# A change to a kernel

A Trainium2 kernel in raw Bass. Each change is traced through the code before it is run; then its result is given, and at the end why.

## The inputs

The reference program's inputs, by name, type and shape:

~~~text
x: float32 [8, 256, 512]
ctx_2048: float32 [8, 256, 512]
mask_BxS2_ff1: float32 [8, 256]
L0_xattn_Wq: float32 [512, 512]
L0_xattn_bq: float32 [512]
L0_xattn_Wk: float32 [512, 512]
L0_xattn_bk: float32 [512]
L0_xattn_Wv: float32 [512, 512]
L0_xattn_bv: float32 [512]
L0_xattn_Wqf: float32 [64, 32]
L0_xattn_Wkf: float32 [64, 32]
L0_xattn_Wo: float32 [512, 512]
L0_xattn_bo: float32 [512]
L0_ffn_w_gate: float32 [2048, 512]
L0_ffn_w_up: float32 [2048, 512]
L0_ffn_w_down: float32 [512, 2048]
L0_ffn_subln_weight: float32 [2048]
~~~

## The kernel

This version passes the check below. Parts that the changes do not touch are left out, as marked.

~~~python
# ... lines 1 to 55 stand in the diff
    F32, F32R, BF16 = mybir.dt.float32, mybir.dt.float32r, mybir.dt.bfloat16
    AF, AX = mybir.ActivationFunctionType, mybir.AxisListType
    KB = 1024
    with ExitStack() as stack:
        size = nc.sbuf_bytes_remaining // 32 * 32 - 32
        base = (nc.sbuf_base + 31) // 32 * 32
        def at(name, offset, shape, dt):
            return nc.alloc_sbuf_tensor_at(name, shape, dt, offset=base + offset)
        o_small, o_wkf, o_wqf, o_bv, o_bo, o_ones, o_sc = 0, 640, 2688, 3712, 5760, 7808, 8320
        o_wa, o_wb, o_wc = 10 * KB, 26 * KB, 42 * KB
# ... lines 66 to 68 left out
        o_x = size - 32 * KB
        o_x -= o_x % 32
        sm = at("sm", o_small, [128, 152], F32)
        ident, bq_c, bk_c, mask_c = sm[:, 0:128], sm[:, 128:132], sm[:, 132:136], sm[:, 136:152]
        wkf_r, wkf_l, wkf_h = at("wkf_r", o_wkf, [128, 256], F32), at("wkf_l", o_wkf, [128, 256], F32R), at("wkf_h", o_wkf + KB, [128, 256], F32R)
        wqf_r, wqf_l, wqf_h = at("wqf_r", o_wqf, [128, 128], F32), at("wqf_l", o_wqf, [128, 128], F32R), at("wqf_h", o_wqf + 512, [128, 128], F32R)
        bv_b, bo_b = at("bv_b", o_bv, [128, 512], F32), at("bo_b", o_bo, [128, 512], F32)
        ones = at("ones", o_ones, [128, 128], F32)
        sc = at("sc", o_sc, [128, 256], F32)
        def weight(name, offset):
            return (at(name + "_r", offset, [128, 4, 512], F32), at(name + "_l", offset, [128, 4, 512], F32R),
                    at(name + "_h", offset + 8 * KB, [128, 4, 512], F32R))
        wk_r, wk_l, wk_h = weight("wk", o_wa)
        wo_r, wo_l, wo_h = weight("wo", o_wa)
        wv_r, wv_l, wv_h = weight("wv", o_wb)
        wq_r, wq_l, wq_h = weight("wq", o_wc)
        wg_q = at("wg_q", o_f, [128, 4, 2048], BF16)
        wu_q = at("wu_q", o_f + 16 * KB, [128, 4, 2048], BF16)
        wd_q = at("wd_q", o_f + 32 * KB, [128, 4, 2048], BF16)
# ... lines 88 to 94 left out
        c_r = [at(f"c_r{i}", o_c + 4 * KB * i, [128, 4, 256], F32) for i in range(3)]
# ... lines 96 to 99 left out
        kp = at("kp", o_c + 28 * KB, [128, 2, 1024], F32)
# ... lines 101 to 105 left out
        x1 = [at(f"x1_{t}", o_x + 2 * KB * xslot(t), [128, 512], F32) for t in range(NT)]
        xqT = [at(f"xqT{t}", o_c + KB * t, [128, 4, 128], BF16) for t in range(NT)]
        xn = [at(f"xn{i}", o_ft + 2 * KB * i, [128, 512], F32) for i in range(3)]
        xnT_h, xnT_l = at("xnT_h", o_ft + 6 * KB, [128, 4, 256], F32R), at("xnT_l", o_ft + 10 * KB, [128, 4, 256], F32R)
        qT_h, qT_l = at("qT_h", o_wb, [128, 4, 256], F32R), at("qT_l", o_wb + 4 * KB, [128, 4, 256], F32R)
        qp = at("qp", o_wb + 8 * KB, [128, 8, 256], F32)
        oT_h, oT_l = at("oT_h", o_c + 16 * KB, [128, 4, 256], F32R), at("oT_l", o_c + 20 * KB, [128, 4, 256], F32R)
        on = at("on", o_c + 24 * KB, [128, 2, 16, 32], F32)
        x2 = [at(f"x2_{i}", o_c + 28 * KB + 2 * KB * i, [128, 512], F32) for i in range(2)]
        xb = [at(f"xb{i}", o_c + 32 * KB + KB * i, [128, 512], BF16) for i in range(2)]
        assert o_c + 34 * KB <= o_x
        g_b = at("g_b", o_wc, [128, 2048], F32)
        y = [at(f"y{i}", o_wc + 8 * KB + 4 * KB * i, [128, 2048], BF16) for i in range(2)]
        a = [at(f"a{i}", o_kv + 8 * KB * i, [128, 2048], F32) for i in range(2)]
        z = [at(f"z{i}", o_wb + 8 * KB * i, [128, 2048], F32) for i in range(2)]
# ... lines 121 to 127 stand in the diff
        def col(i, n=1):
            return sc[:, i:i + n]
        P = Plan()
# ... lines 131 to 137 stand in the diff
                seq += [("K", (b, 0), 2.62), ("K", (b, 1), 2.62), ("KV", b - 1, 1.76)]
            if b in WSB:
                seq += [("WS", WSB.index(b), 0.2)]
            seq += [("V", (b, 0), 2.6), ("V", (b, 1), 2.6)]
            if b == B - 1:
# ... lines 143 to 146 left out
        for b in range(B):
# ... lines 148 to 154 left out
            if nxt:
                seq += [("QF", (b + 1, 1), 1.3)]
                if b + 2 < B:
                    seq += [("TX", (b + 2, 0), 0.3), ("TX", (b + 2, 1), 0.3)]
                seq += [("QKV", (b + 1, 0), 0.9), ("QKV", (b + 1, 1), 0.9)]
# ... lines 160 to 168 stand in the diff
            now += dur
            end[name, key] = now
        order = [(n, k) for n, k, _ in seq]
        def three(e, ps, sh, sl, mh, ml, first, last):
            e.matmul(ps, sh, mh, start=first, stop=False, skip_group_check=True)
            e.matmul(ps, sh, ml, start=False, stop=False, skip_group_check=True)
            return e.matmul(ps, sl, mh, start=False, stop=last, skip_group_check=True)
# ... lines 176 to 190 stand in the diff
        def V(b, t):
            def run(e):
                for k in range(4):
# ... lines 194 to 200 stand in the diff
                wait += [("w_red", WSB.index(b))]
            return wait, run
        def Pk(b, u):
            t, j = u // 2, u % 2
            pb = bank[(4, 5, 2, 3)[u]]
            def run(e):
                for m in (2 * j, 2 * j + 1):
                    ins = three(e, pb[:, (m % 2) * 256:(m % 2) * 256 + 256], kT_h[:, m, t * 128:t * 128 + 128],
                                kT_l[:, m, t * 128:t * 128 + 128], wkf_h[:, :], wkf_l[:, :], True, True)
                return ins
            wait = [("kT_lo", (b, 2 * j)), ("kT_lo", (b, 2 * j + 1)), ("wkf_lo", 0)]
            if u >= 2:
                wait += [("v", (b, u - 2))]
            elif b:
                wait += [("kp", (b - 1, u))]
            return wait, run
        def KV(b):
            def run(e):
                for p in range(8):
                    for t in range(2):
# ... lines 221 to 236 stand in the diff
                    for t in range(2):
                        o = (k % 2) * 256 + t * 128
                        ins = e.transpose(bank[6 + h][:, o:o + 128], xn[(2 * b + t) % 3][:, k * 128:k * 128 + 128], ident)
# ... lines 240 to 248 stand in the diff
        def Q(b, j):
            def run(e):
                for m in (2 * j, 2 * j + 1):
# ... lines 252 to 259 stand in the diff
                    m = 2 * gr + i
                    for sw, mv in ((wqf_h, qT_h), (wqf_h, qT_l), (wqf_l, qT_h)):
                        for par in range(2):
                            r = slice(64 * par, 64 * par + 64)
                            ins = e.matmul(bank[2 + par][:, i * 256:i * 256 + 256], sw[r, :], mv[r, m, :],
                                           start=sw is wqf_h and mv is qT_h, stop=sw is wqf_l, skip_group_check=True)
                return ins
            wait = [("qT_lo", (b, 2 * gr)), ("qT_lo", (b, 2 * gr + 1)), ("wqf_lo", 0)]
            if gr:
                wait += [("qp", (b, 0, 0)), ("qp", (b, 0, 1))]
            elif b:
                wait += [("on", (b - 1, 0, 1)), ("on", (b - 1, 1, 1))]
            else:
                wait += [("kp", (7, 2)), ("kp", (7, 3))]
            return wait, run
        def QKV(b, h):
            def run(e):
                for t in range(2):
                    for p in range(4 * h, 4 * h + 4):
# ... lines 279 to 285 stand in the diff
        def TO(b, h):
            def run(e):
                for k in (2 * h, 2 * h + 1):
                    for t in range(2):
                        o = (k % 2) * 256 + t * 128
                        ins = e.transpose(bank[6 + h][:, o:o + 128], on[:, t, 4 * k:4 * k + 4, :], ident)
                return ins
            wait = [("on", (b, 0, h)), ("on", (b, 1, h))]
            wait += [("xnT_lo", (min(b + 1, 7), h))]
            if b == 7:
                wait += [("oT_lo", (6, h))]
            return wait, run
        def O(b, t):
            def run(e):
                for k in range(4):
# ... lines 301 to 307 stand in the diff
            def run(e):
                for k in range(4):
# ... lines 310 to 328 stand in the diff
        for name, key in order:
            if name == "K" and key[0] == 0:
                continue
            wait, run = units[name](*key) if isinstance(key, tuple) else units[name](key)
            add("tensor", go[name, key], wait, (name, key), run)
        for k in range(4):
            def first(e, k=k):
# ... lines 336 to 342 stand in the diff
        add("gpsimd", -9, [], ("sc_k", 0), lambda e: e.memset(col(c_m05), -0.5))
        add("gpsimd", -9, [], ("sc_k", 1), lambda e: e.memset(col(c_m1, 1), -1.0))
        add("gpsimd", -9, [], ("sc_k", 2), lambda e: e.memset(col(c_magic), MAGIC))
        add("gpsimd", -1, [], ("ones", 0), lambda e: e.memset(ones[:, :], 1.0 / (NI * H)))
# ... lines 347 to 356 stand in the diff
        load("sync", -9.6, "wvl", 0, [], wv_r[:, :, :], wv)
        load("sync", -9.5, "wkfl", 0, [], wkf_r[:, :], wkf)
# ... lines 359 to 365 stand in the diff
        load("sync", end["K", (7, 1)], "wol", 0, [("K", (7, 1))], wo_r[:, :, :], wo)
        def split(tick, name, key, wait, r, h, l, eng="vector", dt=0.6):
            add("scalar", tick, wait, (name + "_hi", key), lambda e: e.activation(h, r, AF.Identity))
            add(eng, tick + dt, [(name + "_hi", key)], (name + "_lo", key), lambda e: e.tensor_tensor(l, r, f32(h), ALU.subtract))
        for k in range(4):
# ... lines 371 to 373 left out
            split(80.0 + 3 * k, "wq", k, [("wql", 0)], wq_r[:, k, :], wq_h[:, k, :], wq_l[:, k, :])
            split(end["V", (7, 1)] + 2 * k, "wo", k, [("wol", 0)], wo_r[:, k, :], wo_h[:, k, :], wo_l[:, k, :])
        split(13.0, "wkf", 0, [("wkfl", 0)], wkf_r[:, :], wkf_h[:, :], wkf_l[:, :])
        split(24.0, "wqf", 0, [("wqfl", 0)], wqf_r[:, :], wqf_h[:, :], wqf_l[:, :])
        for b in range(B):
# ... lines 379 to 397 stand in the diff
                add("vector", end["V", (b, t)] + 0.1, w, ("v", (b, t)),
                    lambda e, t=t: e.tensor_tensor(vm[:, t, :, 0:32], bank[2 + t][:, :].rearrange("p (h d) -> p h d", h=16),
                                                   bv_b[:, :].rearrange("p (h d) -> p h d", h=16), ALU.add))
            for u in range(4):
                t, j = u // 2, u % 2
                w = [("P", (b, u)), ("small", 0)] + ([("KV", b - 1)] if b else [])
                add("vector", end["P", (b, u)] + 0.1, w, ("kp", (b, u)),
                    lambda e, b=b, t=t, j=j, u=u: e.tensor_scalar(kp[:, t, j * 512:j * 512 + 512], bank[(4, 5, 2, 3)[u]][:, :], 0.0,
                                                                  mask_c[:, 2 * b + t:2 * b + t + 1], ALU.max, ALU.mult))
            for q, (eng, name) in enumerate((("scalar", "kv_a"), ("vector", "kv_v"))):
                for h in range(2):
# ... lines 409 to 421 stand in the diff
                abs_before = [("w_abs", (i, c - 1))] if c else ([("w_abs", (i - 1, 7))] if i else [])
                add("scalar", t0 + 1.3 * c, [("wf%d_%d" % (i, c // 2), 0)] + abs_before, ("w_abs", (i, c)),
                    lambda e, rc=rc, i=i, c=c: e.activation(junk[:, :], rc, AF.Abs, accum_out=col(c_asum + 8 * i + c)))
            tw = end["WS", i]
            add("vector", tw + 0.1, [("WS", i)], ("w_red", i),
                lambda e, i=i: e.tensor_reduce(col(c_mean + i), bank[3][:, 0:8], AX.X, ALU.add))
            add("gpsimd", tw + 0.2, [("w_red", i)], ("w_mean", i),
                lambda e, i=i: e.tensor_scalar(col(c_mean + i), col(c_mean + i), 1e-5, None, ALU.max))
            add("gpsimd", tw + 0.3, [("w_mean", i), ("sc_k", 1)], ("w_s", i),
                lambda e, i=i: e.tensor_tensor(col(c_sw + i), col(c_mean + i), col(c_m1), ALU.pow))
            for c in range(8):
# ... lines 433 to 443 stand in the diff
                    lambda e, fc=fc: e.tensor_scalar(fc, fc, -1.0, None, ALU.max))
        ring = lambda t: c_ring + 16 * (t % 4)
        per_tok = c_ring + 64
        for t in range(NT):
# ... lines 448 to 456 stand in the diff
            st, mv, rs = sc[:, s0:s0 + 6], sc[:, s0 + 6:s0 + 8], sc[:, s0 + 8:s0 + 9]
            tl = tx - 6 + 1.5 * tt
            add("vector", tl, [("xl%d" % t, 0)] + ([("xn", t - 4)] if t >= 4 else []), ("ln1", (t, 0)), lambda e, t=t, st=st: e.bn_stats(st, x1[t][:, :]))
            add("vector", tl + 0.7, [("ln1", (t, 0))], ("ln1", (t, 1)), lambda e, mv=mv, st=st: e.bn_aggr(mv, st))
            add("gpsimd", tl + 0.8, [("ln1", (t, 1))], ("ln1v", t), lambda e, mv=mv, rs=rs: e.tensor_scalar(rs, mv[:, 1:2], 1e-5, None, ALU.add))
# ... lines 462 to 470 stand in the diff
                lambda e, t=t: e.tensor_tensor(x1[t][:, :], x1[t][:, :], bo_b[:, :], ALU.add))
        for b in range(B):
            for h in range(2):
# ... lines 474 to 500 stand in the diff
            for h in range(2):
                for t in range(2):
                    ps = bank[(4, 2)[h] + t][:, 0:264].rearrange("p (n c) -> p n c", c=33)
                    i = 2 * h + t
                    dn = sc[:, per_tok + 8 * i:per_tok + 8 * i + 8]
                    t0 = end["QKV", (b, h)] + 0.1 + 0.7 * t
                    prev = [("on", (b - 1, t, h))] if b else []
# ... lines 508 to 514 stand in the diff
            for tt in range(2):
                t = 2 * b + tt
                t0 = end["O", (b, tt)]
                add("vector", t0 + 0.1, [("O", (b, tt)), ("xbo", t)], ("x1", t),
                    lambda e, t=t, tt=tt: e.tensor_tensor(x1[t][:, :], bank[4 + tt][:, :], x1[t][:, :], ALU.add))
                s0 = c_ring + 96 + 16 * (t % 2)
                st, mv, rs, mx = sc[:, s0:s0 + 6], sc[:, s0 + 6:s0 + 8], sc[:, s0 + 8:s0 + 9], sc[:, s0 + 9:s0 + 10]
                iv, s1, u1 = sc[:, s0 + 10:s0 + 11], sc[:, s0 + 11:s0 + 12], sc[:, s0 + 12:s0 + 13]
                cgu = sc[:, c_ring + 128 + t:c_ring + 129 + t]
# ... lines 524 to 530 left out
                add("vector", t0 + 2.8, [("x2", t)] + ([("cgu", t - 2)] if t >= 2 else []), ("mx2", t),
                    lambda e, t=t, mx=mx: e.tensor_reduce(mx, x2[t % 2][:, :], AX.X, ALU.max, apply_absolute_value=True))
                add("gpsimd", t0 + 3.5, [("mx2", t)], ("mx2c", t), lambda e, mx=mx: e.tensor_scalar(mx, mx, 1e-5, None, ALU.max))
                add("gpsimd", t0 + 3.6, [("mx2c", t)] + ([("xt", t - 2)] if t >= 2 else []), ("iv2", t), lambda e, mx=mx, iv=iv: e.tensor_tensor(iv, mx, col(c_m1), ALU.pow))
                add("gpsimd", t0 + 3.7, [("iv2", t)], ("s2", t), lambda e, iv=iv, s1=s1: e.tensor_scalar(s1, iv, 127.0, None, ALU.mult))
# ... lines 536 to 551 stand in the diff
                n = 4 * t + c
# ... lines 553 to 596 stand in the diff
        @block.sync
        def _(e):
            P.emit("sync", e, sems)
            for i in range(4):
                e.wait_ge(sems["st%d" % i], P.count["st%d" % i])
        @block.scalar
        def _(e):
            P.emit("scalar", e, sems)
        @block.vector
        def _(e):
            P.emit("vector", e, sems)
        @block.gpsimd
        def _(e):
            P.emit("gpsimd", e, sems)
        @block.tensor
        def _(e):
            P.emit("tensor", e, sems)
def kernel(**inputs):
# ... lines 615 to 631 left out
    small = np.concatenate([np.eye(128, dtype=np.float32), arr("L0_xattn_bq").reshape(4, 128).T,
# ... lines 633 to 635 left out
        "wk": tiled(arr("L0_xattn_Wk")), "wv": tiled(arr("L0_xattn_Wv")),
# ... lines 637 to 650 left out
~~~

## The check

Each version is built for the chip and then run in the instruction-level simulator with its race detector on. The run must end, and the outputs must be finite and agree with the reference within bounds. A version can fail by a data race, a semaphore race, a deadlock, NaN or inf, wrong values, a read of memory that it has not written, or a refusal by the build. The simulator fills memory that was never written with NaN and refuses most reads of bytes that still belong to an earlier tile. The race detector takes semaphore waits and drains, with what follows from them, as order. Queue order serves between TensorE's matmuls and transposes, except in the row-tile case below; on another engine it does not order a compute instruction's write after an earlier compute instruction's read, whatever the distance. It also counts as data races, when nothing orders them, two engines on one PSUM bank and 32-partition quadrant, reads included; two matmuls from different row tiles of one tiling mode into one bank and quadrant; and two Pool instructions in which different Q7 cores both read or both write the same 16 partitions, the cores being counted from each operand's start partition. A wait on an engine's compute instruction covers its earlier compute instructions. Most reads of SBUF or PSUM bytes last written under another tensor's name are refused, padding included.

## Change 1, to the kernel above

~~~diff
--- before.py
+++ after.py
@@ -1,55 +1,81 @@
 B, S, H, NH, HD, FD, NI = 8, 256, 512, 16, 32, 64, 2048
 NT = 16
 MAGIC = 12582912.0
+WINDOW = {"sync": 4, "scalar": 60, "vector": 60, "gpsimd": 60, "tensor": 3}
+COST = dict(
+    K0=1.3, K=2.6, V=2.6, P=0.65, KV=1.76, WS=0.1, TX=0.43, Q=2.6, QF=1.31, QKV=0.88, TO=0.43, O=2.6, GU=1.73, D=3.46,
+    c0_hi=0.3, wk_hi=0.52, wv_hi=0.52, wq_hi=0.52, wo_hi=0.52, wkf_hi=0.3, wqf_hi=0.2, c_hi=0.52,
+    c0_lo=0.33, wk_lo=0.6, wv_lo=0.6, wq_lo=0.6, wo_lo=0.6, wkf_lo=0.33, wqf_lo=0.2, c_lo=1.23,
+    kT_hi=0.36, kT_lo=0.4, v=0.6, kp=0.66, kv_a=0.16, kv_v=0.2,
+    w_abs=1.04, w_red=0.07, w_mean=0.18, w_s=0.46, w_t=1.13, w_t1=0.6, w_q=0.33, wcc=0.33,
+    ln1=0.34, ln1v=0.18, ln1r=0.46, xn=0.33, xbo=1.22, xnT_hi=0.48, xnT_lo=0.6, qT_hi=0.36, qT_lo=0.4, qp=0.48,
+    den=0.07, rec=0.12, on=0.34, oT_hi=0.48, oT_lo=0.6, x1=0.6,
+    ln2=0.34, ln2v=0.18, ln2r=0.46, x2=0.33, mx2=0.6, mx2c=0.18, iv2=0.46, s2=0.18, u2=0.18, u3=0.33, cgu=0.15, xt=0.71, xbt=0.33,
+    r1=0.48, r2=0.52, a=0.6, ssq=0.61, z=0.6, zg=1.23, mx=0.6, sst=0.07, mxt=0.07, p1=0.1, p3=0.46, p4=0.1,
+    pA=0.1, pI=0.1, pS=0.1, pD=0.1, cgu1=0.15, cgu2=0.18, yt0=1.04, yt=0.6, res=0.66, sc_k=0.05, ones=0.14, vones=0.06, kv0=3.6,
+)
 class Plan:
     def __init__(self):
         self.lists = {e: [] for e in ("sync", "scalar", "vector", "gpsimd", "tensor")}
         self.n = 0
-    def add(self, engine, tick, wait, event, fn, by=1):
-        self.lists[engine].append((tick, self.n, wait, event, fn, by))
+    def add(self, engine, tick, wait, event, fn, by=1, cost=None):
+        if cost is None:
+            cost = COST[event[0]]
+        self.lists[engine].append((tick, self.n, wait, event, fn, by, cost))
         self.n += 1
+    def order(self):
+        left = {e: sorted(ops, key=lambda o: o[:2]) for e, ops in self.lists.items()}
+        free = {e: 0.0 for e in left}
+        when, wire = {}, 0.0
+        self.lists = {e: [] for e in left}
+        while any(left.values()):
+            best = None
+            for e, ops in left.items():
+                pick = None
+                for i, op in enumerate(ops[:WINDOW[e]]):
+                    if all(w in when for w in op[2]):
+                        start = max([free[e]] + [when[w] for w in op[2]])
+                        if pick is None or start < pick[0] - 1e-9:
+                            pick = (start, i)
+                        if start <= free[e]:
+                            break
+                if pick and (best is None or pick[0] < best[0]):
+                    best = (pick[0], e, pick[1])
+            if best is None:
+                raise AssertionError({e: (o[0][3], [w for w in o[0][2] if w not in when]) for e, o in left.items() if o})
+            start, e, i = best
+            op = left[e].pop(i)
+            self.lists[e].append(op)
+            if op[5] == 16:
+                wire = max(wire, start + 1.3) + op[6]
+                free[e], when[op[3]] = start + 0.5, wire + 1.0
+            else:
+                free[e] = start + op[6]
+                when[op[3]] = free[e] + 0.1
     def number(self):
         value, owner, count = {}, {}, {}
         for engine, ops in self.lists.items():
-            ops.sort(key=lambda o: (o[0], o[1]))
-            for _, _, _, event, _, by in ops:
-                if event is None:
-                    continue
+            for _, _, _, event, _, by, _ in ops:
                 name = event[0]
                 assert owner.setdefault(name, engine) == engine, name
                 assert event not in value, event
                 count[name] = count.get(name, 0) + by
                 value[event] = count[name]
         self.value, self.count = value, count
-        at = {e: 0 for e in self.lists}
-        done, moved = {}, True
-        while moved:
-            moved = False
-            for e, ops in self.lists.items():
-                while at[e] < len(ops):
-                    _, _, wait, event, _, _ = ops[at[e]]
-                    if any(done.get(w[0], 0) < value[w] for w in wait):
-                        break
-                    if event is not None:
-                        done[event[0]] = value[event]
-                    at[e] += 1
-                    moved = True
-        for e, ops in self.lists.items():
-            if at[e] < len(ops):
-                missing = [w for w in ops[at[e]][2] if done.get(w[0], 0) < value[w]]
-                raise AssertionError(f"{e} stops before {ops[at[e]][3]}: {missing}")
     def emit(self, name, engine, sems):
         seen = {}
-        for _, _, wait, event, fn, by in self.lists[name]:
+        for _, _, wait, event, fn, by, _ in self.lists[name]:
+            need = {}
             for w in wait:
-                v = self.value[w]
-                if seen.get(w[0], 0) < v:
-                    engine.wait_ge(sems[w[0]], v)
-                    seen[w[0]] = v
+                need[w[0]] = max(need.get(w[0], 0), self.value[w])
+            for producer, v in need.items():
+                if seen.get(producer, 0) < v:
+                    engine.wait_ge(sems[producer], v)
+                    seen[producer] = v
             ins = fn(engine)
-            if event is not None:
-                ins.then_inc(sems[event[0]], by)
+            ins.then_inc(sems[event[0]], by)
 def build(nc, ctxT, x, wk, wv, wq, wo, wg, wu, wd, small, wkf, wqf, bv, bo, g, out):
+    import numpy as np
     from contextlib import ExitStack
     from concourse import mybir
     from concourse.alu_op_type import AluOpType as ALU
@@ -121,7 +147,7 @@
         r1 = [at(f"r1_{i}", o_ft + 2 * KB * i, [128, 512], F32) for i in range(3)]
         r2 = [at(f"r2_{i}", o_ft + 2 * KB * (3 + i), [128, 512], F32) for i in range(3)]
         junk2 = at("junk2", o_ft + 12 * KB, [128, 2048], BF16)
-        yT = [at(f"yT{i}", o_wa + 4 * KB * i, [128, 16, 128], BF16) for i in range(3)]
+        yT = [at(f"yT{i}", o_wa + 4 * KB * i, [128, 16, 128], BF16) for i in range(4)]
         bank = [stack.enter_context(nc.psum_tensor(f"bank{i}", [128, 512], F32)) for i in range(8)]
         c_m05, c_m1, c_magic, c_asum, c_mean, c_sw, c_wc = 0, 1, 2, 4, 28, 32, 36
         c_ring = 40
@@ -131,7 +157,7 @@
         add = P.add
         def f32(ap):
             return ap.bitcast(F32)
-        WSB = (1, 3, 6)
+        WSB, LAG = (1, 3, 6), 3
         seq = [("K", (0, 0), 3.5), ("K", (0, 1), 3.5)]
         for b in range(B):
             if b:
@@ -160,9 +186,9 @@
         seq += [("GU", (0, 2), 1.73), ("GU", (0, 3), 1.73)]
         for t in range(1, NT):
             seq += [("GU", (t, c), 1.73) for c in range(4)]
-            if t >= 2:
-                seq += [("D", t - 2, 3.46)]
-        seq += [("D", NT - 2, 3.46), ("D", NT - 1, 3.46)]
+            if t >= LAG:
+                seq += [("D", t - LAG, 3.46)]
+        seq += [("D", t, 3.46) for t in range(NT - LAG, NT)]
         go, end, now = {}, {}, 6.0
         for name, key, dur in seq:
             go[name, key] = now
@@ -176,15 +202,25 @@
         def project(e, ps, k, m, wh, wl, ah, al):
             return three(e, ps, wh[:, k, m * 128:m * 128 + 128], wl[:, k, m * 128:m * 128 + 128],
                          ah[:, k, :], al[:, k, :], k == 0, k == 3)
+        def every(name, *keys):
+            return [(name, k) for k in keys]
+        def pair(name, b):
+            return every(name, (b, 0), (b, 1))
+        def quad(name, b):
+            return every(name, (b, 0), (b, 1), (b, 2), (b, 3))
         def c_lo(b):
-            return ("c_lo", (b, 3)) if b else ("c0_lo", 3)
+            return every("c_lo", (b, 1), (b, 3)) if b else every("c0_lo", 0, 1, 2, 3)
+        def kvs(b):
+            return pair("kv_a", b) + pair("kv_v", b)
+        def ternary(i):
+            return every("w_q", *((i, c) for c in range(8)))
         def K(b, j):
             def run(e):
                 for m in (2 * j, 2 * j + 1):
                     for k in range(4):
                         ins = project(e, bank[j][:, (m % 2) * 256:(m % 2) * 256 + 256], k, m, wk_h, wk_l, c_h[b % 2], c_l[b % 3])
                 return ins
-            wait = [c_lo(b)]
+            wait = c_lo(b) + (every("wk_lo", 0, 1, 2, 3))
             if b:
                 wait += [("kT_lo", (b - 1, 2 * j)), ("kT_lo", (b - 1, 2 * j + 1))]
             return wait, run
@@ -194,7 +230,7 @@
                     ins = three(e, bank[2 + t][:, :], c_h[b % 2][:, k, t * 128:t * 128 + 128], c_l[b % 3][:, k, t * 128:t * 128 + 128],
                                 wv_h[:, k, :], wv_l[:, k, :], k == 0, k == 3)
                 return ins
-            wait = [c_lo(b), ("wv_lo", 3)]
+            wait = c_lo(b) + every("wv_lo", 0, 1, 2, 3)
             if b:
                 wait += [("kp", (b - 1, 2 + t))]
             if t == 1 and b in WSB:
@@ -221,16 +257,16 @@
                         ins = e.matmul(bank[6 + p // 4][:, (p % 4) * 66:(p % 4) * 66 + 66], kp[:, t, p * 128:p * 128 + 128],
                                        vm[:, t, 2 * p:2 * p + 2, :], start=t == 0, stop=t == 1)
                 return ins
-            wait = [("kp", (b, 3)), ("v", (b, 1)), ("vones", 0)]
+            wait = quad("kp", b) + pair("v", b) + [("vones", 0)]
             if b == 7:
                 wait += [("xnT_lo", (0, 0)), ("xnT_lo", (0, 1))]
             if b:
-                wait += [("kv_a", b - 1), ("kv_v", b - 1)]
+                wait += kvs(b - 1)
             return wait, run
         def WS(i):
             def run(e):
                 return e.matmul(bank[3][:, 0:8], ones[:, :], col(c_asum + 8 * i, 8), start=True, stop=True)
-            return [("w_abs", (i, 7)), ("ones", 0), ("kp", (WSB[i] - 1, 3))], run
+            return every("w_abs", *((i, c) for c in range(8))) + [("ones", 0), ("kp", (WSB[i] - 1, 3))], run
         def TX(b, h):
             def run(e):
                 for k in (2 * h, 2 * h + 1):
@@ -240,9 +276,9 @@
                 return ins
             wait = [("xn", 2 * b), ("xn", 2 * b + 1), ("small", 0)]
             if b == 0:
-                wait += [("kv_a", 6), ("kv_v", 6)]
+                wait += kvs(6)
             elif b == 1:
-                wait += [("kv_a", 7), ("kv_v", 7)]
+                wait += kvs(7)
             else:
                 wait += [("oT_lo", (b - 2, h))]
             return wait, run
@@ -252,8 +288,8 @@
                     for k in range(4):
                         ins = project(e, bank[j][:, (m % 2) * 256:(m % 2) * 256 + 256], k, m, wq_h, wq_l, xnT_h, xnT_l)
                 return ins
-            prev = [("qT_lo", (b - 1, 2 * j + 1))] if b else [("kT_lo", (7, 2 * j + 1))]
-            return [("xnT_lo", (b, 0)), ("xnT_lo", (b, 1)), ("wq_lo", 3)] + prev, run
+            prev = every("qT_lo" if b else "kT_lo", *(((b - 1) if b else 7, m) for m in (2 * j, 2 * j + 1)))
+            return pair("xnT_lo", b) + every("wq_lo", 0, 1, 2, 3) + prev, run
         def QF(b, gr):
             def run(e):
                 for i in range(2):
@@ -279,7 +315,7 @@
                         ins = e.matmul(bank[(4, 2)[h] + t][:, (p % 4) * 66:(p % 4) * 66 + 66], qp[:, p, t * 128:t * 128 + 128],
                                        kv[b][:, p, :], start=True, stop=True)
                 return ins
-            wait = [("qp", (b, h, 0)), ("qp", (b, h, 1)), ("kv_a", b), ("kv_v", b), ("kv0", 0)]
+            wait = [("qp", (b, h, 0)), ("qp", (b, h, 1)), ("kv0", 0)] + kvs(b)
             if h == 0:
                 wait += [("x1", 2 * b - 2), ("x1", 2 * b - 1)] if b else [("kp", (7, 0)), ("kp", (7, 1))]
             return wait, run
@@ -301,7 +337,7 @@
                     ins = three(e, bank[4 + t][:, :], oT_h[:, k, t * 128:t * 128 + 128], oT_l[:, k, t * 128:t * 128 + 128],
                                 wo_h[:, k, :], wo_l[:, k, :], k == 0, k == 3)
                 return ins
-            return [("oT_lo", (b, 0)), ("oT_lo", (b, 1)), ("wo_lo", 3), ("on", (b, t, 0))], run
+            return pair("oT_lo", b) + every("wo_lo", 0, 1, 2, 3) + [("on", (b, t, 0))], run
         def GU(t, c):
             n = 4 * t + c
             pg, pu = bank[2 * (n % 3)], bank[2 * (n % 3) + 1]
@@ -310,19 +346,19 @@
                     e.matmul(pg[:, :], xqT[t][:, k, :], wg_q[:, k, c * 512:c * 512 + 512], start=k == 0, stop=k == 3)
                     ins = e.matmul(pu[:, :], xqT[t][:, k, :], wu_q[:, k, c * 512:c * 512 + 512], start=k == 0, stop=k == 3)
                 return ins
-            wait = [("xqT%d" % (t % 2), t), ("w_q", (1, 7))]
+            wait = [("xqT%d" % (t % 2), t)] + ternary(0) + ternary(1)
             if n >= 3:
                 wait += [("r1", n - 3), ("a", n - 3)]
             else:
-                wait += {0: [("qT_lo", (7, 3))], 1: [("on", (7, 0, 1)), ("on", (7, 1, 1))], 2: [("x1", 14), ("x1", 15)]}[n]
+                wait += {0: [("qT_lo", (7, m)) for m in range(4)], 1: [("on", (7, 0, 1)), ("on", (7, 1, 1))], 2: [("x1", 14), ("x1", 15)]}[n]
             return wait, run
         def D(t):
             def run(e):
                 for k in range(16):
-                    ins = e.matmul(bank[6 + t % 2][:, :], yT[t % 3][:, k, :], wd_q[:, k // 4, (k % 4) * 512:(k % 4) * 512 + 512],
+                    ins = e.matmul(bank[6 + t % 2][:, :], yT[t % 4][:, k, :], wd_q[:, k // 4, (k % 4) * 512:(k % 4) * 512 + 512],
                                    start=k == 0, stop=k == 15)
                 return ins
-            wait = [("yT%d" % (t % 3), t), ("w_q", (2, 7))]
+            wait = [("yT%d" % (t % 4), t)] + ternary(2)
             wait += [("res", t - 2)] if t >= 2 else [("oT_lo", (7, t))]
             return wait, run
         units = dict(K=K, V=V, P=Pk, KV=KV, WS=WS, TX=TX, Q=Q, QF=QF, QKV=QKV, TO=TO, O=O, GU=GU, D=D)
@@ -336,7 +372,7 @@
                 for m in range(4):
                     ins = project(e, bank[(0, 1, 6, 7)[m]][:, 0:256], k, m, wk_h, wk_l, c_h[0], c_l[0])
                 return ins
-            add("tensor", 6.0 + 0.5 * k, [("c0_lo", k), ("wk_lo", k)], ("K", (0, k // 2)) if k == 3 else ("K0", k), first)
+            add("tensor", 6.0 + 0.5 * k, [("c0_lo", k), ("wk_lo", k)], ("K", (0, 1)) if k == 3 else ("K0", k), first)
         K0 = ("K", (0, 1))
         def Kend(b, j):
             return K0 if b == 0 else ("K", (b, j))
@@ -347,10 +383,11 @@
         add("gpsimd", -1, [], ("vones", 0), lambda e: e.memset(vm[:, :, :, 32:33], 1.0))
         add("gpsimd", 5, [], ("kv0", 0), lambda e: e.memset(kv_all[:, :, :, :], 0.0))
         def load(engine, tick, name, key, wait, dst, src):
-            add(engine, tick, wait, (name, key), lambda e: e.dma_start(dst, src), by=16)
-        load("sync", -10, "c0a", 0, [], c_r[0][:, 0:1, :], ctxT[0][:, 0:1, :])
-        load("scalar", -10, "wk0", 0, [], wk_r[:, 0:1, :], wk[:, 0:1, :])
-        load("gpsimd", -10, "wk1", 0, [], wk_r[:, 1:2, :], wk[:, 1:2, :])
+            size = 4 * int(np.prod(dst.shape))
+            add(engine, tick, wait, (name, key), lambda e: e.dma_start(dst, src), by=16, cost=size / 360e3)
+        load("gpsimd", -10, "c0a", 0, [], c_r[0][:, 0:1, :], ctxT[0][:, 0:1, :])
+        load("sync", -10, "wk0", 0, [], wk_r[:, 0:1, :], wk[:, 0:1, :])
+        load("sync", -9.85, "wk1", 0, [], wk_r[:, 1:2, :], wk[:, 1:2, :])
         load("sync", -9.9, "c0b", 0, [], c_r[0][:, 1:4, :], ctxT[0][:, 1:4, :])
         load("sync", -9.8, "wk2", 0, [], wk_r[:, 2:4, :], wk[:, 2:4, :])
         load("sync", -9.7, "small", 0, [], sm[:, :], small)
@@ -359,7 +396,7 @@
         load("sync", -9.4, "bvl", 0, [], bv_b[:, :], bv.broadcast_to([128, 512]))
         for b in range(1, B):
             tick = go["K", (b, 0)] - 12 if b > 2 else -9.3 + 0.1 * b
-            load("sync", tick, "c%d" % (b % 3), b, [("V", (b - 3, 1)), c_lo(b - 3)] if b >= 3 else [], c_r[b % 3][:, :, :], ctxT[b])
+            load("sync", tick, "c%d" % (b % 3), b, pair("V", b - 3) + c_lo(b - 3) if b >= 3 else [], c_r[b % 3][:, :, :], ctxT[b])
         load("sync", 8, "wqfl", 0, [], wqf_r[:, :], wqf)
         load("sync", 8, "bol", 0, [], bo_b[:, :], bo.broadcast_to([128, 512]))
         load("sync", 60, "wql", 0, [], wq_r[:, :, :], wq)
@@ -379,19 +416,19 @@
             if b:
                 wait = [("c%d" % (b % 3), b)]
                 if b >= 2:
-                    wait += [("V", (b - 2, 1))]
+                    wait += pair("V", b - 2)
                 for k in (1, 3):
                     s = slice(k - 1, k + 1)
                     split(go["K", (b, 0)] - 8 + k, "c", (b, k), wait, c_r[b % 3][:, s, :], c_h[b % 2][:, s, :], c_l[b % 3][:, s, :], "gpsimd", 1.0)
             for j in range(2):
                 t0 = end["K", (b, j)]
-                w = [Kend(b, j), ("small", 0)] + ([("P", (b - 1, 3))] if b else [])
+                w = [Kend(b, j), ("small", 0)] + (quad("P", b - 1) if b else [])
                 for i in range(2):
                     m = 2 * j + i
                     ps = bank[j][:, i * 256:i * 256 + 256] if b else bank[(0, 1, 6, 7)[m]][:, 0:256]
                     add("scalar", t0 + 0.1 + 0.35 * i, w, ("kT_hi", (b, m)),
                         lambda e, m=m, ps=ps: e.activation(kT_h[:, m, :], ps, AF.Identity, bias=bk_c[:, m:m + 1]))
-                    add("vector", t0 + 0.8 + 0.35 * i, [("kT_hi", (b, 2 * j + 1))], ("kT_lo", (b, m)),
+                    add("vector", t0 + 0.8 + 0.35 * i, every("kT_hi", (b, 2 * j), (b, 2 * j + 1)), ("kT_lo", (b, m)),
                         lambda e, m=m, ps=ps: e.scalar_tensor_tensor(kT_l[:, m, :], ps, bk_c[:, m:m + 1], f32(kT_h[:, m, :]), ALU.add, ALU.subtract))
             for t in range(2):
                 w = [("V", (b, t)), ("bvl", 0)] + ([("KV", b - 1)] if b else [])
@@ -409,13 +446,13 @@
                     src = bank[6 + h][64 * q:64 * q + 64, 0:264].rearrange("p (n c) -> p n c", c=66)[:, :, 33 * q:33 * q + 33]
                     dst = kv[b][64 * q:64 * q + 64, 4 * h:4 * h + 4, 33 * q:33 * q + 33]
                     run = (lambda e, d=dst, s=src: e.copy(d, s)) if q == 0 else (lambda e, d=dst, s=src: e.tensor_copy(d, s))
-                    add(eng, end["KV", b] + 0.1 + 0.3 * h, [("KV", b), ("kv0", 0)], (name, b) if h else (name + "0", b), run)
+                    add(eng, end["KV", b] + 0.1 + 0.3 * h, [("KV", b), ("kv0", 0)], (name, (b, h)), run)
         w_start = (14.0, 40.0, 84.0)
         for i, (src, t0) in enumerate(zip((wg, wu, wd), w_start)):
             for c in range(4):
                 w, tick = [], (0.0, 20.0)[i] + c if i < 2 else end["WS", 1] + 4.5 + 4 * c
                 if i == 2:
-                    w = [("w_t1", (1, 2 * c + 1))]
+                    w = every("w_t1", (1, 2 * c), (1, 2 * c + 1))
                 load("sync", tick, "wf%d_%d" % (i, c), 0, w, raw[i][c][:, :], src[:, c, :])
             for c in range(8):
                 rc = raw[i][c // 2][:, (c % 2) * 1024:(c % 2) * 1024 + 1024]
@@ -433,11 +470,11 @@
                 rc = raw[i][c // 2][:, (c % 2) * 1024:(c % 2) * 1024 + 1024]
                 fc = final[i][:, c // 2, (c % 2) * 1024:(c % 2) * 1024 + 1024]
                 tq = tw + 1.0 + 2.0 * c
-                add("scalar", tq, [("w_s", i), ("sc_k", 2), ("w_abs", (i, 7))], ("w_t", (i, c)),
+                add("scalar", tq, [("w_s", i), ("sc_k", 2), ("w_abs", (i, c))], ("w_t", (i, c)),
                     lambda e, rc=rc, i=i: e.activation(rc, rc, AF.Identity, bias=col(c_magic), scale=col(c_sw + i)))
                 w = [("w_t", (i, c))]
                 if i == 1:
-                    w += [("w_t1", (0, 7))]
+                    w += every("w_t1", *((0, d) for d in range(8)))
                 add("vector", tq + 1.0, w, ("w_t1", (i, c)),
                     lambda e, rc=rc, fc=fc: e.tensor_scalar(fc, rc, MAGIC, 1.0, ALU.subtract, ALU.min))
                 add("vector", tq + 1.5, [("w_t1", (i, c))], ("w_q", (i, c)),
@@ -448,9 +485,9 @@
             b, tt = t // 2, t % 2
             w = []
             if 5 <= t < 13:
-                w = [("w_t1", (2, 7))]
+                w = every("w_t1", *((2, d) for d in range(8)))
             elif t >= 13:
-                w = [("KV", 7), ("w_abs", (2, 7))]
+                w = [("KV", 7)] + every("w_abs", *((2, d) for d in range(8)))
             tx = go["TX", (b, 0)]
             load("sync", tx - 14 + tt, "xl%d" % t, 0, w, x1[t][:, :], x[t * 128:t * 128 + 128, :])
             s0 = ring(t)
@@ -462,9 +499,9 @@
             add("gpsimd", tl + 0.9, [("ln1v", t), ("sc_k", 0)], ("ln1r", t), lambda e, rs=rs: e.tensor_tensor(rs, rs, col(c_m05), ALU.pow))
             w = [("ln1r", t)]
             if t >= 3:
-                w += [("TX", ((t - 3) // 2, 1))]
+                w += pair("TX", (t - 3) // 2)
             if t < 3:
-                w += [("w_t1", (2, 3))]
+                w += quad("w_t1", 2)
             add("vector", tl + 1.6, w, ("xn", t),
                 lambda e, t=t, mv=mv, rs=rs: e.tensor_scalar(xn[t % 3][:, :], x1[t][:, :], mv[:, 0:1], rs, ALU.subtract, ALU.mult))
             add("gpsimd", tl + 2.6, [("xn", t), ("bol", 0)], ("xbo", t),
@@ -474,27 +511,27 @@
                 s = slice(2 * h, 2 * h + 2)
                 flat = lambda ap: ap.rearrange("p k n -> p (k n)")
                 t0 = end["TX", (b, h)]
-                w = [("TX", (b, h))] + ([("Q", (b - 1, 1))] if b else [("w_t1", (2, 3))])
+                w = [("TX", (b, h))] + (pair("Q", b - 1) if b else quad("w_t1", 2))
                 add("scalar", t0 + 0.1, w, ("xnT_hi", (b, h)), lambda e, s=s, h=h: e.activation(flat(xnT_h[:, s, :]), bank[6 + h][:, :], AF.Identity))
                 add("vector", t0 + 0.6, [("xnT_hi", (b, h))], ("xnT_lo", (b, h)),
                     lambda e, s=s, h=h: e.tensor_tensor(flat(xnT_l[:, s, :]), bank[6 + h][:, :], f32(flat(xnT_h[:, s, :])), ALU.subtract))
                 t0 = end["TO", (b, h)]
-                w = [("TO", (b, h))] + ([("O", (b - 1, 1))] if b else [("P", (7, 3))])
+                w = [("TO", (b, h))] + (pair("O", b - 1) if b else quad("P", 7))
                 add("scalar", t0 + 0.1, w, ("oT_hi", (b, h)), lambda e, s=s, h=h: e.activation(flat(oT_h[:, s, :]), bank[6 + h][:, :], AF.Identity))
                 add("vector", t0 + 0.6, [("oT_hi", (b, h))], ("oT_lo", (b, h)),
                     lambda e, s=s, h=h: e.tensor_tensor(flat(oT_l[:, s, :]), bank[6 + h][:, :], f32(flat(oT_h[:, s, :])), ALU.subtract))
             for j in range(2):
                 t0 = end["Q", (b, j)]
-                w = [("Q", (b, j)), ("small", 0)] + ([("QF", (b - 1, 1))] if b else [("V", (7, 1))])
+                w = [("Q", (b, j)), ("small", 0)] + (pair("QF", b - 1) if b else pair("V", 7))
                 for i in range(2):
                     m = 2 * j + i
                     ps = bank[j][:, i * 256:i * 256 + 256]
                     add("scalar", t0 + 0.1 + 0.35 * i, w, ("qT_hi", (b, m)),
                         lambda e, m=m, ps=ps: e.activation(qT_h[:, m, :], ps, AF.Identity, bias=bq_c[:, m:m + 1]))
-                    add("vector", t0 + 0.8 + 0.35 * i, [("qT_hi", (b, 2 * j + 1))], ("qT_lo", (b, m)),
+                    add("vector", t0 + 0.8 + 0.35 * i, every("qT_hi", (b, 2 * j), (b, 2 * j + 1)), ("qT_lo", (b, m)),
                         lambda e, m=m, ps=ps: e.scalar_tensor_tensor(qT_l[:, m, :], ps, bq_c[:, m:m + 1], f32(qT_h[:, m, :]), ALU.add, ALU.subtract))
                 for par in range(2):
-                    w = [("QF", (b, j))] + ([("QKV", (b - 1, 1))] if b else [("V", (7, 1))])
+                    w = [("QF", (b, j))] + (pair("QKV", b - 1) if b else pair("V", 7))
                     dst = qp[:, 4 * j:4 * j + 4, :].rearrange("p (i q) n -> p i q n", q=2)[:, :, par, :]
                     add("scalar", end["QF", (b, j)] + 0.1 + 0.5 * par, w, ("qp", (b, j, par)),
                         lambda e, dst=dst, par=par: e.activation(dst, bank[2 + par][:, :].rearrange("p (i n) -> p i n", i=2), AF.Relu))
@@ -508,7 +545,7 @@
                     add("vector", t0, [("QKV", (b, h))] + prev, ("den", (b, t, h)),
                         lambda e, dn=dn, ps=ps: e.tensor_scalar(dn, ps[:, :, 32], 1e-8, None, ALU.add))
                     add("vector", t0 + 0.1, [("den", (b, t, h))], ("rec", (b, t, h)), lambda e, dn=dn: e.reciprocal(dn, dn))
-                    w = [("rec", (b, t, h))] + ([("TO", (b - 1, h))] if b else [("P", (7, 3)), ("KV", 7)])
+                    w = [("rec", (b, t, h))] + ([("TO", (b - 1, h))] if b else quad("P", 7) + [("KV", 7)])
                     add("vector", t0 + 0.2, w, ("on", (b, t, h)),
                         lambda e, dn=dn, ps=ps, t=t, h=h: e.tensor_tensor(on[:, t, 8 * h:8 * h + 8, :], ps[:, :, 0:32],
                                                                           dn.unsqueeze(2).broadcast_to([128, 8, 32]), ALU.mult))
@@ -536,16 +573,21 @@
                 add("gpsimd", t0 + 3.8, [("mx2c", t)], ("u2", t), lambda e, mx=mx, u1=u1: e.tensor_scalar(u1, mx, 1.0 / 127.0, None, ALU.mult))
                 add("gpsimd", t0 + 3.9, [("u2", t)], ("u3", t), lambda e, u1=u1, cgu=cgu: e.tensor_scalar(cgu, u1, u1, u1, ALU.mult, ALU.mult))
                 add("gpsimd", t0 + 4.0, [("u3", t), ("wcc", 0)], ("cgu", t), lambda e, cgu=cgu: e.tensor_tensor(cgu, cgu, col(c_wc), ALU.mult))
+                c2 = sc[:, c_ring + 192 + t:c_ring + 193 + t]
+                add("gpsimd", t0 + 4.1, [("cgu", t)], ("cgu1", t), lambda e, c2=c2, cgu=cgu: e.tensor_tensor(c2, cgu, cgu, ALU.mult))
+                add("gpsimd", t0 + 4.2, [("cgu1", t)], ("cgu2", t), lambda e, c2=c2: e.tensor_scalar(c2, c2, 1.0 / NI, None, ALU.mult))
                 add("scalar", t0 + 4.5, [("s2", t), ("x2", t), ("mx2", t)], ("xt", t),
                     lambda e, t=t, s1=s1: e.activation(x2[t % 2][:, :], x2[t % 2][:, :], AF.Identity, bias=col(c_magic), scale=s1))
                 add("vector", t0 + 5.3, [("xt", t)] + ([("xqT%d" % (t % 2), t - 2)] if t >= 2 else []), ("xbt", t),
                     lambda e, t=t: e.tensor_scalar(xb[t % 2][:, :], x2[t % 2][:, :], MAGIC, None, ALU.subtract))
-                add("sync", t0 + 5.8, [("xbt", t), ("V", (7, 1))], ("xqT%d" % (t % 2), t), lambda e, t=t: e.dma_start_transpose(xqT[t][:, :, :], xb[t % 2][:, :]), by=16)
+                add("sync", t0 + 5.8, [("xbt", t)] + pair("V", 7), ("xqT%d" % (t % 2), t), lambda e, t=t: e.dma_start_transpose(xqT[t][:, :, :], xb[t % 2][:, :]), by=16, cost=0.5)
         add("gpsimd", end["WS", 1] + 0.5, [("w_mean", 0), ("w_mean", 1)], ("wcc", 0),
             lambda e: e.tensor_scalar(col(c_wc), col(c_mean), col(c_mean), col(c_mean + 1), ALU.mult, ALU.mult))
-        load("sync", go["QKV", (7, 0)], "gl", 0, [("Q", (7, 1))], g_b[:, :], g.broadcast_to([128, 2048]))
+        load("sync", go["QKV", (7, 0)], "gl", 0, pair("Q", 7), g_b[:, :], g.broadcast_to([128, 2048]))
+        def on_pool(t):
+            return (0, 2) if t < NT - 1 else ()
         for t in range(NT):
-            cgu = sc[:, c_ring + 128 + t:c_ring + 129 + t]
+            cgu, c2 = sc[:, c_ring + 128 + t:c_ring + 129 + t], sc[:, c_ring + 192 + t:c_ring + 193 + t]
             s0 = c_ring + 144 + 24 * (t % 2)
             ss, mx, q = sc[:, s0:s0 + 4], sc[:, s0 + 4:s0 + 8], [sc[:, s0 + 8 + i:s0 + 9 + i] for i in range(10)]
             for c in range(4):
@@ -553,44 +595,48 @@
                 pg, pu = bank[2 * (n % 3)], bank[2 * (n % 3) + 1]
                 cs = slice(c * 512, c * 512 + 512)
                 t0 = end["GU", (t, c)]
-                first = [("Q", (7, 1))] if n < 3 else []
+                first = pair("Q", 7) if n < 3 else []
                 add("scalar", t0 + 0.1, [("GU", (t, c))] + ([("r2", n - 3)] if n >= 3 else first), ("r1", n),
                     lambda e, n=n, pg=pg: e.activation(r1[n % 3][:, :], pg[:, :], AF.Relu))
                 add("scalar", t0 + 0.6, [("r1", n)] + ([("a", n - 3)] if n >= 3 else first), ("r2", n),
                     lambda e, n=n: e.activation(r2[n % 3][:, :], r1[n % 3][:, :], AF.Square))
                 w = [("r2", n), ("GU", (t, c))]
-                w += [("z", (t - 2, c)), ("ssq", (t - 2, c))] if t >= 2 else [("QKV", (7, 1))]
+                w += [("zg" if c in on_pool(t - 2) else "z", (t - 2, c)), ("ssq", (t - 2, c))] if t >= 2 else pair("QKV", 7)
                 add("vector", t0 + 1.2, w, ("a", n), lambda e, n=n, t=t, cs=cs, pu=pu: e.tensor_tensor(a[t % 2][:, cs], pu[:, :], r2[n % 3][:, :], ALU.mult))
-                add("scalar", t0 + 1.9, [("a", n)] + ([("sst", t - 2)] if t >= 2 else [("Q", (7, 1))]), ("ssq", (t, c)),
+                add("scalar", t0 + 1.9, [("a", n)] + ([("sst", t - 2)] if t >= 2 else pair("Q", 7)), ("ssq", (t, c)),
                     lambda e, t=t, c=c, cs=cs, ss=ss: e.activation(junk2[:, cs], a[t % 2][:, cs], AF.Square, accum_out=ss[:, c:c + 1]))
-                w = [("a", n), ("gl", 0)] + ([("yt", t - 2)] if t >= 2 else [("QKV", (7, 1))])
-                add("vector", t0 + 1.9, w, ("z", (t, c)), lambda e, t=t, cs=cs: e.tensor_tensor(z[t % 2][:, cs], a[t % 2][:, cs], g_b[:, cs], ALU.mult))
-                add("vector", t0 + 2.6, [("z", (t, c))] + ([("mxt", t - 2)] if t >= 2 else []), ("mx", (t, c)),
+                zn = "zg" if c in on_pool(t) else "z"
+                w = [("a", n), ("gl", 0)] + (pair("yt", t - 2) if t >= 2 else pair("QKV", 7))
+                add("gpsimd" if zn == "zg" else "vector", t0 + 1.9, w, (zn, (t, c)),
+                    lambda e, t=t, cs=cs: e.tensor_tensor(z[t % 2][:, cs], a[t % 2][:, cs], g_b[:, cs], ALU.mult))
+                add("vector", t0 + 2.6, [(zn, (t, c))] + ([("mxt", t - 2)] if t >= 2 else []), ("mx", (t, c)),
                     lambda e, t=t, c=c, cs=cs, mx=mx: e.tensor_reduce(mx[:, c:c + 1], z[t % 2][:, cs], AX.X, ALU.max, apply_absolute_value=True))
             t0 = end["GU", (t, 3)] + 3.3
             prev = lambda n: [(n, t - 2)] if t >= 2 else []
-            add("vector", t0, [("ssq", (t, 3))] + prev("p1"), ("sst", t), lambda e, q=q, ss=ss: e.tensor_reduce(q[0], ss, AX.X, ALU.add))
-            add("vector", t0 + 0.1, [("mx", (t, 3))] + prev("pA"), ("mxt", t), lambda e, q=q, mx=mx: e.tensor_reduce(q[1], mx, AX.X, ALU.max))
-            G = lambda i, wait, name, fn: add("gpsimd", t0 + 0.2 + 0.1 * i, wait, (name, t), fn)
-            G(0, [("sst", t), ("cgu", t)], "p1", lambda e, q=q, cgu=cgu: e.tensor_scalar(q[2], q[0], cgu, cgu, ALU.mult, ALU.mult))
-            G(1, [("p1", t)], "p2", lambda e, q=q: e.tensor_scalar(q[2], q[2], 1.0 / NI, 1e-6, ALU.mult, ALU.add))
-            G(2, [("p2", t)], "p3", lambda e, q=q: e.tensor_tensor(q[3], q[2], col(c_m05), ALU.pow))
-            G(3, [("p3", t)], "p4", lambda e, q=q, cgu=cgu: e.tensor_tensor(q[4], q[3], cgu, ALU.mult))
-            G(4, [("p4", t), ("mxt", t)], "pA", lambda e, q=q: e.tensor_scalar(q[5], q[1], q[4], 1e-5, ALU.mult, ALU.max))
-            G(5, [("pA", t)], "pI", lambda e, q=q: e.tensor_tensor(q[6], q[5], col(c_m1), ALU.pow))
-            G(6, [("pI", t)] + prev("yt"), "pS", lambda e, q=q: e.tensor_scalar(q[7], q[6], 127.0, q[4], ALU.mult, ALU.mult))
-            G(7, [("pA", t), ("w_mean", 2)] + prev("res"), "pD", lambda e, q=q: e.tensor_scalar(q[8], q[5], 1.0 / 127.0, col(c_mean + 2), ALU.mult, ALU.mult))
-            t1 = t0 + 2.5
-            add("scalar", t1, [("pS", t), ("mx", (t, 3))], ("yt0", t),
-                lambda e, t=t, q=q: e.activation(z[t % 2][:, :], z[t % 2][:, :], AF.Identity, bias=col(c_magic), scale=q[7]))
-            add("vector", t1 + 2.0, [("yt0", t), ("Q", (7, 1))] + ([("yT%d" % ((t - 2) % 3), t - 2)] if t >= 2 else []), ("yt", t),
-                lambda e, t=t: e.tensor_scalar(y[t % 2][:, :], z[t % 2][:, :], MAGIC, None, ALU.subtract))
-            add("sync", t1 + 3.2, [("yt", t)] + ([("D", t - 3)] if t >= 3 else [("O", (7, 1))]), ("yT%d" % (t % 3), t),
-                lambda e, t=t: e.dma_start_transpose(yT[t % 3][:, :, :], y[t % 2][:, :]), by=16)
+            add("vector", t0, quad("ssq", t) + prev("p1"), ("sst", t), lambda e, q=q, ss=ss: e.tensor_reduce(q[0], ss, AX.X, ALU.add))
+            add("vector", t0 + 0.1, quad("mx", t) + prev("pA"), ("mxt", t), lambda e, q=q, mx=mx: e.tensor_reduce(q[1], mx, AX.X, ALU.max))
+            V_ = lambda i, wait, name, fn: add("vector", t0 + 0.2 + 0.1 * i, wait, (name, t), fn)
+            V_(0, [("sst", t), ("cgu2", t)] + prev("p3"), "p1", lambda e, q=q, c2=c2: e.tensor_scalar(q[2], q[0], c2, 1e-6, ALU.mult, ALU.add))
+            add("gpsimd", t0 + 0.4, [("p1", t)] + prev("p4"), ("p3", t), lambda e, q=q: e.tensor_tensor(q[3], q[2], col(c_m05), ALU.pow))
+            V_(3, [("p3", t)], "p4", lambda e, q=q, cgu=cgu: e.tensor_tensor(q[4], q[3], cgu, ALU.mult))
+            V_(4, [("p4", t), ("mxt", t)], "pA", lambda e, q=q: e.tensor_scalar(q[5], q[1], q[4], 1e-5, ALU.mult, ALU.max))
+            V_(5, [("pA", t)], "pI", lambda e, q=q: e.reciprocal(q[6], q[5]))
+            V_(6, [("pI", t)] + (pair("yt0", t - 2) if t >= 2 else []), "pS", lambda e, q=q: e.tensor_scalar(q[7], q[6], 127.0, q[4], ALU.mult, ALU.mult))
+            V_(7, [("pA", t), ("w_mean", 2)], "pD", lambda e, q=q: e.tensor_scalar(q[8], q[5], 1.0 / 127.0, col(c_mean + 2), ALU.mult, ALU.mult))
+            for h in range(2):
+                hs = slice(1024 * h, 1024 * h + 1024)
+                t1 = go["GU", (t + 1, 3)] + 1.6 + h if t < NT - 2 else t0 + 2 + h
+                add("scalar", t1, [("pS", t), ("mxt", t)], ("yt0", (t, h)),
+                    lambda e, t=t, q=q, hs=hs: e.activation(z[t % 2][:, hs], z[t % 2][:, hs], AF.Identity, bias=col(c_magic), scale=q[7]))
+                add("vector", t1 + 1.0, [("yt0", (t, h))] + pair("Q", 7) + ([("yT%d" % ((t - 2) % 4), t - 2)] if t >= 2 else []), ("yt", (t, h)),
+                    lambda e, t=t, hs=hs: e.tensor_scalar(y[t % 2][:, hs], z[t % 2][:, hs], MAGIC, None, ALU.subtract))
+            add("sync", t1 + 1.2, [("yt", (t, 0)), ("yt", (t, 1))] + ([("D", t - 4)] if t >= 4 else pair("O", 7)), ("yT%d" % (t % 4), t),
+                lambda e, t=t: e.dma_start_transpose(yT[t % 4][:, :, :], y[t % 2][:, :]), by=16, cost=1.8)
             t2 = end["D", t]
             add("vector", t2 + 0.1, [("D", t), ("pD", t)], ("res", t),
                 lambda e, t=t, q=q: e.scalar_tensor_tensor(x1[t][:, :], bank[6 + t % 2][:, :], q[8], x1[t][:, :], ALU.mult, ALU.add))
-            add("sync", t2 + 0.8, [("res", t)], ("st%d" % (t % 4), t), lambda e, t=t: e.dma_start(out[t * 128:t * 128 + 128, :], x1[t][:, :]), by=16)
+            add("sync", t2 + 0.8, [("res", t)], ("st%d" % (t % 4), t), lambda e, t=t: e.dma_start(out[t * 128:t * 128 + 128, :], x1[t][:, :]), by=16, cost=0.73)
+        P.order()
         P.number()
         sems = {name: stack.enter_context(nc.semaphore("s_" + name)) for name in P.count}
         block = stack.enter_context(nc.Block())
~~~

### Trace

**1. Diff hunks in order.**
- Plan: `order()` is a list scheduler with `WINDOW` and `COST`. `number()` loses its sort and its done check. `emit` merges waits per semaphore.
- `yT` grows from 3 to 4 buffers at `o_wa`, and semaphore `yT3` is new. `LAG` is 3: D(t-3) follows GU(t).
- `every`, `pair` and `quad` widen the waits in K, V, KV, WS, TX, Q, QKV, O, GU and D.
- `kv_a0` and `kv_v0` fold into keys (b,h) of `kv_a` and `kv_v`.
- Loads: `c0a` moves to gpsimd, and `wk0` and `wk1` to sync.
- Splits, most ternary waits, LN, `on`, `qp` and `oT` get wider waits.
- New `cgu1` and `cgu2` write sc column 232+t.
- FFN: z moves to Pool for c 0 and 2 as `zg`. The p chain moves mostly to vector, `p2` goes, and `pI` becomes a reciprocal. `yt0` and `yt` split into halves. `pD` loses `prev("res")`.

**2. Scheduler.** Can `order()` pick an instruction before its producers? `all(w in when for w in op[2])` forbids it, and a stuck state raises the assertion. The lists come from one simulated order in which every wait precedes its user, so they cannot form a cycle. Each event name has one owner, and values are numbered in the final list order. The new danger is any pair of accesses that relied on tick order without a wait.

**3. Space and columns.** Four `yT` of 4 KB fill `o_wa` from 10 KB to 26 KB, exactly up to `o_wb`. The first writes there overwrite wo: t below 4 waits `pair("O", 7)`, and t at 4 or more waits D(t-4). In sc, `c2` takes 232 to 247, cgu takes 168 to 183, and the q slots run from 184 to at most 225. No overlap, and sc has 256 columns.

**4. DMA semaphores.** yT(t) waits D(t-4), which waited yT(t-4), so two DMAs never share `yT%d` in flight. xqT(t) follows xbt(t), which waits xqT(t-2). c(b) waits V(b-3) and c_lo(b-3), which need the earlier load. `st%d` is waited only at its full total. These waits cannot be met by mixed increments.

**5. PSUM banks, with tensor window 3.** Can V(b,1) overtake WS in bank 3? It waits `w_red`. QKV(b,1) in banks 2 and 3 waits qp(b,1,·), after QF(b,1). The next QF waits on(b,·,1). TX(b) waits oT_lo(b-2,h), and TO(b) waits xnT_lo(b+1,h). GU(n) waits r1(n-3) and a(n-3). D(t) in bank 6+t%2 waits res(t-2). kT_lo waits both kT_hi of its bank, so scalar and vector stay apart. No open pair appears.

**6. z on Pool.** For c=0, t=2: a(8) waits zg(0,0) and ssq(0,0), the two readers of that a slice. zg(2,0) waits both yt(0,·) before overwriting z. mx waits zg, mxt waits quad mx, and yt0 waits mxt. For t=15 `on_pool` is empty, and the wait uses on_pool(13), which is (0,2). The operands are SBUF fp32, so Pool touches no PSUM. All of these start at partition 0, so the Q7 cores keep to their own partitions.

**7. The p chain's reused columns.** Slots alternate by t%2.
- q[0]: sst(t) waits p1(t-2).
- q[2]: p1(t) waits p3(t-2).
- q[3]: p3(t) waits p4(t-2).
- q[7]: pS(t) waits yt0(t-2) in both halves.
- q[4] and q[5]: earlier vector readers are covered, because p4(t) waits p3(t) on Pool, which waits vector's p1(t).

q[8] is left. Its writer is `V_(7, [("pA", t), ("w_mean", 2)], "pD", ...)`. Its reader is res, with `bank[6 + t % 2][:, :], q[8], x1[t]`, waiting D(t) and pD(t). The removed term was `prev("res")`. Is res(t-2) still issued before pD(t)?

**8. First trip, t=2.** With LAG 3, tensor's order is GU(2,0..3), GU(3,0..3), D(0). Take E as the end of GU(2,3). The tick of pD(2) is E+3.3+0.2+0.7 = E+4.2. GU(3) takes 4 × 1.73 = 6.92, and D(0) 3.46, so D(0) ends at E+10.38 and res(0) has tick E+10.48. pD(2) comes about 6 us sooner.

**9. Could the scheduler reverse that?** pD(2) needs pA, p4, p3, p1, sst and the ssq of tile 2, all fed by GU(2,3). None needs D(0). Window 3 lets D(0) be considered only after GU(3,1) has gone, and it would be chosen early only if GU(3,2) were late. GU(3,2) waits a(11), which is a of (2,3). After that a, the chain to pD is about 0.6+0.1+0.1+0.5+0.3 us plus at most one Pool zg of 1.23 or so, against 3.46 for D alone. Once each tile carries a D, vector work per tile is about 8.5 us against tensor's 10.4. Vector takes the first ready entry by tick, which is pD(2).

**10. Effect.** pD(2) overwrites column 184+16 = 200. Then res(0) multiplies D(0) by tile 2's row scales. Middle trip, t=8: pD(8) precedes D(6), which follows GU(9). Last trip, t=15: pD(15) is at E'+4.2, where E' is the end of GU(15,3). The tail runs D(12), D(13), ending at E'+6.92, so res(13) reads tile 15's scale. Tiles 0 to 13 all take another tile's scale. Tiles 14 and 15 are right. The scales come from per-row maxima (q[5]), so they differ noticeably while staying finite.

**11. Would the detector report it as a race first?** The pair is pD(2)'s write followed by res(0)'s read, both on vector. Between them stands mx(3,2), which waits zg(3,2), which waits a(3,2) (tick about E+6.4), issued after pD(2). A wait on an engine's compute instruction covers its earlier compute instructions, so the write is ordered before the read. The wrong order is thus a fully synchronised one. For the next write, pD(4) follows p3(4), which waits p1(4), issued after res(0), so that overwrite is ordered too.

**12. Other places.** cgu reaches p4 through cgu2 and p1. junk2 slices are rewritten by ssq(t,c) after a(n), which waits scalar's r2(n), issued well after ssq(t-1,c). `w_t` waits w_s, behind all the w_abs. The left-out lines on x2 and ln2 cannot be judged.

**13. Weighing.** The lag grew to 3 while q[8] kept two slots and its guard on res(t-2) went away. On the printed schedule the overwrite occurs for fourteen tiles, with finite values. The forecast is wrong values; a race report on that column is the lesser possibility.

Verdict before the run: it gives wrong values (chance of passing: 7 in 100).

### Result

The version failed with a data race.

~~~text
RaceCondition: Single-core race (core 0)
READ(sc_59) without proper synchronization with prior op WRITE(sc_59) which is DVE instruction #555, but this READ is only synchronized with DVE instructions through #554.
Prior Instruction I-2549 : DVE TensorScalarPtr out=[dt.float32@sc_59_set+224:[[256, 128], [1, 1]]] in=[dt.float32@sc_59_set+221:[[256, 128], [1, 1]], 0.007874015748031496, dt.float32@sc_59_set+30:[[256, 128], [1, 1]]] op0=AluOpType.mult reverse0=False op1=AluOpType.mult reverse1=False apply_transpose=False is_tensor_scalar_addr=False is_scalar_tensor_tensor=False is_tensor_tensor_scan=False negate_second_output=False  update:S[s_pD]++1
Current Instruction I-2556 : DVE TensorScalarPtr wait:S[s_pD]>=2 out=[dt.float32@x1_1_102_set:[[512, 128], [1, 512]]] in=[dt.float32@bank7_set:[[512, 128], [1, 512]], dt.float32@sc_59_set+224:[[256, 128], [1, 1]], dt.float32@x1_1_102_set:[[512, 128], [1, 512]]] op0=AluOpType.mult reverse0=False op1=AluOpType.add reverse1=False apply_transpose=False is_tensor_scalar_addr=False is_scalar_tensor_tensor=True is_tensor_tensor_scan=False negate_second_output=False  update:S[s_res]++1
~~~

## Trying a fix

Steps 7 to 10 found this fault: column 224 is q[8] of odd tiles, #555 is pD(3), and the reader with bank7 and s_pD>=2 is res(1). Only step 11's ordering claim fails. The dropped prev("res") must return; pA then needs prev("pD"), since q[5] is read later.

~~~diff
--- before.py
+++ after.py
@@ -620,8 +620,8 @@
             add("gpsimd", t0 + 0.4, [("p1", t)] + prev("p4"), ("p3", t), lambda e, q=q: e.tensor_tensor(q[3], q[2], col(c_m05), ALU.pow))
             V_(3, [("p3", t)], "p4", lambda e, q=q, cgu=cgu: e.tensor_tensor(q[4], q[3], cgu, ALU.mult))
-            V_(4, [("p4", t), ("mxt", t)], "pA", lambda e, q=q: e.tensor_scalar(q[5], q[1], q[4], 1e-5, ALU.mult, ALU.max))
+            V_(4, [("p4", t), ("mxt", t)] + prev("pD"), "pA", lambda e, q=q: e.tensor_scalar(q[5], q[1], q[4], 1e-5, ALU.mult, ALU.max))
             V_(5, [("pA", t)], "pI", lambda e, q=q: e.reciprocal(q[6], q[5]))
             V_(6, [("pI", t)] + (pair("yt0", t - 2) if t >= 2 else []), "pS", lambda e, q=q: e.tensor_scalar(q[7], q[6], 127.0, q[4], ALU.mult, ALU.mult))
-            V_(7, [("pA", t), ("w_mean", 2)], "pD", lambda e, q=q: e.tensor_scalar(q[8], q[5], 1.0 / 127.0, col(c_mean + 2), ALU.mult, ALU.mult))
+            V_(7, [("pA", t), ("w_mean", 2)] + prev("res"), "pD", lambda e, q=q: e.tensor_scalar(q[8], q[5], 1.0 / 127.0, col(c_mean + 2), ALU.mult, ALU.mult))
             for h in range(2):
                 hs = slice(1024 * h, 1024 * h + 1024)
~~~

Each pD(t) now follows res(t-2), so two q[8] slots suffice, and pA(t) cannot overwrite q[5] before pD(t-2) has read it. The new chain pA(t), pD(t-2), res(t-4), D(t-4) runs only to older tiles, so it closes no cycle; no column or semaphore is added. What remains is that the moved pD entries shift the list schedule, or that a later pair without a wait was hidden behind this stop. A pass is the likelier outcome. Chance of passing: 79 in 100.

The patched version passed the check.

The run confirms that the patched version passes; it was not run on a chip. The patch cures the fault: `prev("res")` holds each slot until it is read. It also makes pA(t) wait, through pD(t-2), for res(t-4). "pA then needs" is unproven: no run tested that hunk alone. "Only step 11's ordering claim fails" is too narrow: the verdict "wrong values" failed too. "#555 is pD(3)" is likely.

## Why change 1 failed

The check's rule decides: a wait on an engine's compute instruction covers that one and its earlier compute instructions, never a later one, and vector queue order does not stand in. Before the change, `prev("res")` kept the later write behind the reader.

A chip would be harmed too (not run): in the emitted order tile 1's residual uses another tile's scale, and a semaphore for the later write would not restore the overwritten value.

The trace in hindsight. Steps 7 to 10 reached the cause. Step 11 gave the wrong label. For a read after the wrong write it tested one pair, pD(2) and res(0), put mx(3,2) between them by tick, and from that called the wrong order "a fully synchronised one" without testing the other trips. Step 13 built on this when it made a race report "the lesser possibility".

That rested on step 9, which dismissed an early D because GU(3,2) would have to be late. `WINDOW` gives tensor 3, so D(1) may be picked once GU(4,1) is gone, as soon as its start beats the waiting GU's. The ids I-2549 and I-2556 lie close together, which does not fit the roughly 6 us gap of step 8. An early D(1) is the likely reason (not run).

The printed code showed that no listed wait of res, `[("D", t), ("pD", t)]`, names the later pD. Any order had to come by accident through other instructions, and so needed testing on every trip. Step 10's count of fourteen tiles is likewise tick arithmetic that no run confirmed; the pass of the patched version does not confirm it either.

To carry over. When a change lengthens a pipeline lag and drops a wait that guarded a two-slot scratch column, compare the slot count with the new lag. Treat an unguarded reuse on the vector engine as a data race before wrong values, unless waits or drains, with what follows from them, order each pair.
